# A change to a kernel

A Trainium2 kernel in raw Bass. Each change is traced through the code before it is run; then its result is given, and at the end why.

## The inputs

The reference program's inputs, by name, type and shape:

~~~text
x: float32 [6250, 256]
src: int32 [206250]
dst: int32 [206250]
L0_gnn_W: float32 [256, 64]
L0_gnn_Wl: float32 [4, 64]
L0_gnn_Wr: float32 [4, 64]
L0_gnn_b: float32 [64]
L0_mix_t: float32 [4]
L0_mix_w_qkv: float32 [256, 384]
L0_mix_mem_kv: float32 [2, 4, 32, 4]
L0_mix_w_out: float32 [128, 256]
L0_mix_b_out: float32 [256]
L0_mix_g_out: float32 [256]
L0_mix_g_pre: float32 [256]
L0_ffn_router_w: float32 [8, 256]
L0_ffn_w1: float32 [8, 256, 256]
L0_ffn_b1: float32 [8, 256]
L0_ffn_w2: float32 [8, 256, 256]
L0_ffn_b2: float32 [8, 256]
~~~

## The kernel

This version passes the check below. Parts that the changes do not touch are left out, as marked.

~~~python
import concourse.bass as bass
from concourse import mybir
from contextlib import ExitStack
ALU = mybir.AluOpType
ACT = mybir.ActivationFunctionType
AX = mybir.AxisListType
F32 = mybir.dt.float32
I32 = mybir.dt.int32
U32 = mybir.dt.uint32
P = 128
LN_EPS = 1e-5
TINY = 1e-12
ROW_BITS = 7
NODE_BITS = 13
PAD_NODE = (1 << NODE_BITS) - 1
KEY_BASE = 0x20000000
def make_plan(levels):
    plan = []
    for k in range(1, ROW_BITS + 1):
        plan += [("plain", "A", k, j) for j in range(k - 1, -1, -1)]
    for k in range(ROW_BITS + 1, levels + 1):
        plan.append(("enter", "B", k, k - 1))
        plan += [("plain", "B", k, j) for j in range(k - 2, ROW_BITS - 1, -1)]
        plan.append(("enter", "A", k, ROW_BITS - 1))
        plan += [("plain", "A", k, j) for j in range(ROW_BITS - 2, -1, -1)]
    return plan
def inner(x, w, part):
    v = x[:, part[0]:part[1], :].rearrange("p t (g b l) -> p (t g) b l", b=2, l=w)
    return v[:, :, 0, :], v[:, :, 1, :]
def directed(x, w, a, d, part):
    v = x[:, part[0]:part[1], :].rearrange("p t (g d a b l) -> p (t g) d a b l", d=2, a=a, b=2, l=w)
    return v[:, :, d, :, 0, :], v[:, :, d, :, 1, :]
def outer(x, u, nb):
    n = nb // (2 * u) * (2 * u)
    pairs = []
    if n:
        v = x[:, 0:n, :].rearrange("p (q b u) m -> p q b (u m)", b=2, u=u)
        pairs.append((v[:, :, 0, :], v[:, :, 1, :]))
    left = nb - n - u
    if left > 0:
        pairs.append((x[:, n:n + left, :], x[:, n + u:nb, :]))
        return pairs, (n + left, n + u)
    return pairs, (n, nb)
# ... lines 44 to 58 left out
        def pick(x, d):
            v = x[:, 0:12, :].rearrange("p (q d b) m -> p q d b m", d=2, b=2)
            return v[:, :, d, 0, :], v[:, :, d, 1, :]
# ... lines 62 to 68 left out
def run(eng, n, unroll, head, body):
    end = head + (n - head) // unroll * unroll
    for i in range(head):
        body(i, i % unroll)
    if end > head:
        with eng.Fori(0, (end - head) // unroll) as turn:
            for u in range(unroll):
                body(turn * unroll + (head + u), (head + u) % unroll)
    for i in range(end, n):
        body(i, i % unroll)
def after(eng, sem, i, lag, per=1):
    if isinstance(i, int) and i < lag:
        return
    eng.wait_ge(sem, (i - lag + 1) * per)
def bcast(ap, axis, n):
    v = ap.unsqueeze(axis)
    shape = list(v.shape)
    shape[axis] = n
    return v.broadcast_to(shape)
def gps_layer(nc, x, src, dst, W, Wl, Wr, gnn_b, w_qkv, mem_kv, w_out, b_out, g_out, g_pre,
              router_w, w1, b1, w2, b2, out):
    N, D = x.shape
    E = src.shape[0]
    HD, C = Wl.shape
    _, MH, MD, MEM = mem_kv.shape
    HID = MH * MD
    NE, _, F = w1.shape
    T = -(-N // P)
    TAIL = N - (T - 1) * P
    SCALE = float(MD) ** -0.5
    KC = D // P
    TS = 7
    NS = T // TS
    PARTS = ((0, 2), (2, 5), (5, 7))
    SLOTS = [(2 * TS * P * (b - a) + NE * (P - 1)) // P for a, b in PARTS]
    SLOT0 = [sum(SLOTS[:p]) for p in range(len(PARTS))]
    NSLOT = sum(SLOTS)
    assert T == TS * NS and HID == P and D == HD * C and F == D
    BLK = P * P
    NB = -(-E // BLK)
    LEVELS = (NB * BLK - 1).bit_length()
    assert NB == 13 and LEVELS == 18 and N <= PAD_NODE
    FULL = (NB - 1) * BLK
    ROWS = (E - FULL) // P
    REST = E - FULL - ROWS * P
    HALVES = ((0, 8), (8, NB))
    GT = 2
    GE = GT * P
    RING = 8
    HOTS = 8
    NG = (E + T * (GE - 1)) // GE
    GW = C + HD
    RW = D + HD
    GC = -(-NG // P)
# ... lines 123 to 125 left out
    table_d = nc.dram_tensor("gather_table", (T * P, GW), F32).ap()
    sorted_d = nc.dram_tensor("sorted_edges", (NB * BLK * 2,), F32).ap()
    groups_d = nc.dram_tensor("group_table", (2, P * GC), I32).ap()
    bases_d = nc.dram_tensor("group_bases", (P * GC,), F32).ap()
    slots_d = [nc.dram_tensor(f"slot_rows{p}", (n * P, D), F32).ap() for p, n in enumerate(SLOTS)]
    expert_d = [nc.dram_tensor(f"expert_rows{p}", (n * P, D), F32).ap() for p, n in enumerate(SLOTS)]
    with ExitStack() as ctx:
        def sb(name, shape, dt=F32):
            return ctx.enter_context(nc.sbuf_tensor(name, shape, dt))
        def sem(name):
            return ctx.enter_context(nc.semaphore(name))
        ps = ctx.enter_context(nc.psum_tensor("ps", [P, 8, 512], F32))
        ident = sb("ident", [P, P])
        ones = sb("ones", [P, P])
        lane = sb("lane", [P, P])
        lane_i = sb("lane_i", [P, P], I32)
        row_i = sb("row_i", [P, 1], I32)
        rowf = sb("rowf", [P, 1])
        sign7 = sb("sign7", [P, 1])
        eps_t = sb("eps_t", [P, 1])
        base = sb("base", [P, T, D])
        mv = sb("mv", [P, T, 2])
        rstd = sb("rstd", [P, T])
        rstd1 = sb("rstd1", [P, T])
        nmr = sb("nmr", [P, T])
        rsc = sb("rsc", [P, T])
        tmpT = sb("tmpT", [P, T])
        el_all = sb("el_all", [P, T, HD + 1])
        big = sb("big", [P, T * RW])
        kv = big[:, 0:T * 2 * HID].rearrange("p (t c) -> p t c", t=T)
        att = big[:, 0:T * D].rearrange("p (t c) -> p t c", t=T)
        acc = big[:, :].rearrange("p (t c) -> p t c", t=T)
        n_sort = NB * P
        A_Q, A_TB = 0, T * HID
        A_E = A_TB + T * GW
        A_K = A_E + 2 * n_sort
        A_END1 = A_K + 3 * n_sort
        A_W1, A_W2 = 0, NE * KC * F
        A_B = A_W2 + NE * KC * D
        A_F = A_B + 2 * NE * D
        A_END2 = max(A_F + TS * D + 18 * D, A_END1 + P * GC)
        A_G = A_K
        arena = sb("arena", [P, max(A_END1, A_END2)])
        q_all = arena[:, A_Q:A_TB].rearrange("p (t c) -> p t c", t=T)
        tb = arena[:, A_TB:A_E].rearrange("p (t c) -> p t c", t=T)
        src_i = arena[:, A_E:A_E + n_sort].bitcast(I32).rearrange("p (t l) -> p t l", t=NB)
# ... lines 172 to 178 left out
        b2_b = arena[:, A_B + NE * D:A_F].rearrange("p (e f) -> p e f", e=NE)
        low = arena[:, A_F:A_F + TS * D].rearrange("p (t c) -> p t c", t=TS)
        def pages(first, n):
            return [arena[:, A_F + (TS + first + i) * D:A_F + (TS + first + i + 1) * D] for i in range(n)]
        slot_y, hidT, slot_o, tokT = pages(0, 4), pages(4, 2), pages(6, 3), pages(9, 3)
        back = [arena[:, A_F + i * 2 * D:A_F + (i + 1) * 2 * D].rearrange("p (c d) -> p c d", c=2) for i in range(3)]
# ... lines 185 to 192 left out
        assert P * GC <= A_END2 - A_END1 and A_G + GT * (RING * GW + (HOTS + 2) * P + 2 * RW) <= A_END1
        wcat = sb("wcat", [P, KC, GW + HD + 3 * HID])
        CQ = GW + HD
        wlr = sb("wlr", [2 * HD, C])
        wlrT = sb("wlrT", [C, 2 * HD])
        gpre_t = sb("gpre_t", [P, KC])
        wout_s = sb("wout_s", [P, D])
        rows_b = sb("rows_b", [P, 2, D])
        gnnb_t = sb("gnnb_t", [P, C])
        mk_t = sb("mk_t", [P, 2, MEM])
        rw_s = sb("rw_s", [NE, D])
# ... lines 204 to 226 left out
        DLAG, PLAG = 5, 1
        trow = sb("trow", [3, P * GC + RING], I32)
        kd = [sb(f"kd{i}", [P, GT, 2]) for i in range(RING)]
        def ring(start, n, width):
            return [arena[:, start + i * GT * width:start + (i + 1) * GT * width].rearrange("p (c w) -> p c w", c=GT) for i in range(n)]
# ... lines 232 to 273 left out
        s_base = sem("s_base")
# ... lines 275 to 305 left out
        s_pd = sem("s_pd")
# ... lines 307 to 309 left out
        s_fill = sem("s_fill")
        s_eexp = sem("s_eexp")
        s_sd = sem("s_sd")
        s_y = sem("s_y")
# ... lines 314 to 320 left out
        s_sy = [sem(f"s_sy{i}") for i in range(len(slot_y))]
        s_sTp = sem("s_sTp")
        s_sT = sem("s_sT")
        s_h = sem("s_h")
# ... lines 325 to 335 left out
        at = {}
        def sl(i, n=1):
            return slice(i, i + n) if isinstance(i, int) else bass.ds(i, n)
        NW = 14
        FIRST = 1
        assert RING * GE <= FIRST * BLK
        EARLY = 30
        LATE = [(EARLY, 39), (39, T)]
        COUNTS = [0, 0, 13, 8, 12, 16]
        assert sum(COUNTS) == T
        CTX = [(0, 21), (21, T)]
        ROWS_AT = 6
        CHUNKS = [(0, 11), (11, 24), (24, 38), (38, T)]
        assert (LEVELS - ROW_BITS) == ROWS_AT + len(CHUNKS) + 1
        pd = [0]
        seen = {}
        def part_of(j):
            return max(p for p in range(len(PARTS)) if SLOT0[p] <= j)
        def stores_before(q, j):
            return 16 * len(range(q, j, len(slot_o)))
        LATE_ST = NS - 1
        AT = {"elu": 0, "x2": 1, "stats": 2, "sd": 3, "rstd": 4, "max": 5, "y": 5, "lexp": 6, "turn": 6, "top": 7, "copy": 7, "logits": 8,
              "add": 9, "max6": 16, "lexp6": 17, "top6": 18, "rank": 20, "slots": 21}
        MERGE = {}
        for t in range(PARTS[0][0] * TS, PARTS[0][1] * TS):
            MERGE[SLOT0[1] + 10 + 2 * t] = t
        for t in range(PARTS[1][0] * TS, PARTS[1][1] * TS):
            MERGE[SLOT0[2] + 9 + (t - PARTS[1][0] * TS) * 5 // 4] = t
        LAG = 4
        assert max(MERGE) < NSLOT + LAG and len(MERGE) == PARTS[1][1] * TS and NS == 7
        def merged_by(s):
            return [t for q, t in MERGE.items() if q == s - 3 and t % TS == TS - 1]
        def gathered(g, u):
            return (g - u) * (16 * GT // RING) + 16 * GT
        def loaded(g, u):
            return (g - u) * (16 // RING) + 16
        def blocks_of(eng, row, g):
            return nc.values_load_multi_w_load_instructions(
                trow[row:row + 1, sl(g, RING)], engines=[eng.engine], min_val=0, max_val=T - 1,
                skip_runtime_bounds_check_because="DVE clamps the block to T - 1 where it works the table out, and the rest of the row is zero")[1]
        def experts_of(eng, j):
            return nc.values_load_multi_w_load_instructions(
                expert[0:1, j:j + 8], engines=[eng.engine], min_val=0, max_val=NE - 1,
                skip_runtime_bounds_check_because="DVE clamps the expert to NE - 1 where it works the table out, and the rest of the row is zero")[1]
        @block.vector
        def _(dve):
            n = [0]
            def step(ins, name=None):
                ins.then_inc(s_step, 1)
                n[0] += 1
                if name:
                    at[name] = n[0]
                dve.wait_ge(s_step, n[0])
# ... lines 389 to 395 left out
            step(dve.tensor_scalar(sign7[:, :], sign7[:, :], 2.0, -1.0, ALU.mult, ALU.add))
            step(dve.memset(el_all[:, :, HD:HD + 1], 1e30), "const")
            dve.wait_ge(s_once, 1)
            small = ps[:, 4, :]
            dve.tensor_copy(wT[:, :, :], small[0:C, 0:KC * P].rearrange("p (k n) -> p k n", k=KC))
            dve.tensor_copy(wlrT[:, :], small[0:C, KC * P:KC * P + 2 * HD])
            o = KC * P + 2 * HD
            dve.tensor_copy(rwT[:, :, :], small[:, o:o + KC * NE].rearrange("p (k e) -> p k e", k=KC))
            o += KC * NE
            step(dve.tensor_copy(gpre_t[:, :], small[:, o:o + KC]), "small")
            for k in range(KC):
                step(dve.tensor_scalar(wcat[:, k, CQ:], wcat[:, k, CQ:], gpre_t[:, k:k + 1], None, ALU.mult))
            dve.wait_ge(s_once, 2)
            step(dve.tensor_copy(wcat[:, :, C:CQ], ps[:, 5, 0:KC * 2 * HD].rearrange("p (k h) -> p k h", k=KC)), "wcat")
            dve.wait_ge(s_xl, 16 * 5)
            for t in range(T):
                ins = dve.bn_stats(stats[:, t, :], base[:, t, :])
            step(ins)
            for t in range(T):
                ins = dve.bn_aggr(mv[:, t, :], stats[:, t, :])
            step(ins, "mv")
            dve.wait_ge(s_aonce, 1)
            step(dve.reciprocal(rstd[:, :], tmpT[:, :]))
            step(dve.scalar_tensor_tensor(out=nmr[:, :], in0=mv[:, :, 0], scalar=-1.0, in1=rstd[:, :], op0=ALU.mult, op1=ALU.mult), "nmr")
            step(dve.tensor_scalar(rstd1[:, :], rstd[:, :], 1.0, None, ALU.add))
            step(dve.tensor_tensor(tmpT[:, :], mv[:, :, 1], rstd[:, :], ALU.mult))
            step(dve.tensor_tensor(tmpT[:, :], tmpT[:, :], rstd[:, :], ALU.mult), "norm2")
            dve.wait_ge(s_aonce, 2)
            step(dve.tensor_scalar(tmpT[:, :], tmpT[:, :], TINY, None, ALU.max))
            step(dve.reciprocal(rsc[:, :], tmpT[:, :]))
            step(dve.tensor_scalar(rsc[:, :], rsc[:, :], float(D) ** 0.5, None, ALU.mult), "rsc")
            q4 = q_all[:, :, :].rearrange("p t (h d) -> p (t h) d", h=MH)
            def attention(level, place):
                piece = (level, place)
                if piece == (2, 0):
                    dve.wait_ge(s_kv, T)
                    step(dve.tensor_reduce(kmaxp[:, :], kv[:, 0:T - 1, 0:HID].rearrange("p t c -> p c t"), AX.X, ALU.max))
                    step(dve.tensor_tensor(kmaxp[0:TAIL, :], kmaxp[0:TAIL, :], kv[0:TAIL, T - 1, 0:HID], ALU.max), "kmaxp")
                if piece == (2, 1):
                    dve.wait_ge(s_once, 3)
                    step(dve.tensor_reduce(kmx[:, 0:1], ps[:, 4, 0:P], AX.X, ALU.max))
                    step(dve.tensor_reduce(kmx[:, 1:2], mk_t[:, 0, :], AX.X, ALU.max))
                    step(dve.tensor_tensor(kmx[:, 0:1], kmx[:, 0:1], kmx[:, 1:2], ALU.max))
                    step(dve.tensor_scalar(kmx[:, 2:3], kmx[:, 0:1], -1.0, None, ALU.mult), "nkmx")
                    dve.wait_ge(s_base, T)
                    step(dve.tensor_scalar(kdiag[:, :], ident[:, :], kmx[:, 0:1], None, ALU.mult), "kdiag")
                if piece == (2, 2):
                    dve.wait_ge(s_once, 4)
                    step(dve.tensor_copy(kmaxb[:, :], ps[:, 5, 0:P]), "kmaxb")
                if piece == (2, 3):
                    step(dve.tensor_reduce(qst[:, 0, :], q4, AX.X, ALU.max), "qmax")
                if piece == (3, 0):
                    dve.wait_ge(s_once, 5)
# ... lines 449 to 500 left out
            for kind, side, k, j in plan:
# ... lines 502 to 508 left out
                if kind == "plain" and j >= 2 * ROW_BITS:
                    dve.wait_ge(s_key, m)
                    reads, lone = outer(a, 1 << (j - 2 * ROW_BITS), NB)
                    for (al, ah), (bl, bh) in zip(reads, outer(b, 1 << (j - 2 * ROW_BITS), NB)[0]):
                        dve.tensor_tensor(bl, al, ah, ALU.min).then_inc(s_key, 1)
                        dve.tensor_tensor(bh, al, ah, ALU.max).then_inc(s_key, 1)
                        m += 2
                    dve.tensor_copy(b[:, lone[0]:lone[1], :], a[:, lone[0]:lone[1], :]).then_inc(s_key, 1)
                    m += 1
                    done = [m, m]
                elif kind == "plain":
                    w = 1 << (j if side == "A" else j - ROW_BITS)
                    for h, part in enumerate(HALVES):
# ... lines 522 to 526 left out
                        for (al, ah), (bl, bh), up in views:
                            dve.tensor_tensor(bl, al, ah, ALU.min if up else ALU.max).then_inc(s_key, 1)
                            dve.tensor_tensor(bh, al, ah, ALU.max if up else ALU.min).then_inc(s_key, 1)
                            m += 2
                        done[h] = m
# ... lines 532 to 568 left out
            def logit(g, u, part):
# ... lines 570 to 572 left out
                if part == 0:
                    dve.wait_ge(s_el, g + 1)
                    dve.wait_ge(s_gat[u], gathered(g, u))
                    dve.tensor_tensor(zz[0], pz[:, :, 0:HD], gat[u][:, :, C:GW], ALU.add).then_inc(s_z, 1)
                if part == 1:
                    dve.wait_ge(s_z, g * 3 + 1)
                    dve.scalar_tensor_tensor(out=zz[1], in0=zz[0], scalar=0.2, in1=zz[0], op0=ALU.mult, op1=ALU.max).then_inc(s_z, 1)
                if part == 2:
                    dve.wait_ge(s_z, g * 3 + 2)
                    dve.tensor_tensor(zz[2], pz[:, :, HD:HD + 1].broadcast_to([P, GT, HD]), zz[1], ALU.min).then_inc(s_z, 1)
            def one_hot(g, u):
                dve.wait_ge(s_loc, g + 1)
                after(dve, s_agg, g, HOTS)
                dve.tensor_tensor(hot[u % HOTS][:, :, :], bcast(plane, 1, GT), bcast(loc[u % 2][:, :], 2, P), ALU.is_equal).then_inc(s_hot, 1)
            def weigh(g, u):
                par = u % 2
                dve.wait_ge(s_e, g + 1)
                e4 = bcast(pw, 3, C)
                x4 = bcast(gat[u][:, :, 0:C], 2, HD)
                dve.tensor_tensor(wx[par][:, :, 0:D].rearrange("p c (h d) -> p c h d", h=HD), x4, e4, ALU.mult).then_inc(s_wx, 1)
            def add_up(g, par, b):
                dve.wait_ge(s_agg, g + 1)
                if isinstance(g, int) and g == 0:
                    dve.wait_ge(s_zero, 2)
                after(dve, s_acc, g, 1)
                dve.tensor_tensor(acc[:, bass.ds(b, 1), :], ps[:, 4 + par:5 + par, 0:RW], acc[:, bass.ds(b, 1), :], ALU.add).then_inc(s_acc, 1)
            def group(g, u):
                now = g if isinstance(g, int) else NG // 2
                thinks = 2 <= now < NG + 2
                if u == 0:
                    home[0] = blocks_of(dve, 1, g)
                if thinks:
                    logit(g - 2, (u - 2) % RING, 0)
                if now < NG:
                    one_hot(g, u)
                if thinks:
                    logit(g - 2, (u - 2) % RING, 1)
                if 5 <= now < NG + 5:
                    add_up(g - 5, (u - 5) % 2, home[0][u])
                if thinks:
                    logit(g - 2, (u - 2) % RING, 2)
                if 3 <= now < NG + 3:
                    weigh(g - 3, (u - 3) % RING)
            run(dve, NG, RING, RING, group)
            for g in range(NG, NG + 5):
                group(g, g % RING)
            dve.wait_ge(s_acc, NG)
            def did(ins, name=None):
                ins.then_inc(s_pd, 1)
                pd[0] += 1
                if name:
                    seen[name] = pd[0]
                dve.wait_ge(s_pd, pd[0])
            dn = [den[:, k_, :].rearrange("p (t h) -> p t h", t=TS) for k_ in range(2)]
            def tiles(st):
                return slice(st * TS, st * TS + TS)
            def average(st):
                rows = acc[:, tiles(st), :]
                heads = rows[:, :, 0:D].rearrange("p t (h d) -> p t h d", h=HD)
                did(dve.tensor_scalar(dn[0], rows[:, :, D:RW], TINY, None, ALU.max))
                did(dve.reciprocal(dn[1], dn[0]))
                did(dve.tensor_tensor(heads, heads, bcast(dn[1], 3, C), ALU.mult))
                did(dve.tensor_tensor(heads, heads, bcast(bcast(gnnb_t[:, :], 1, HD), 1, TS), ALU.add))
                did(dve.tensor_scalar(low, rows[:, :, 0:D], 0.0, None, ALU.min), ("neg", st))
            def elu(st):
                rows = acc[:, tiles(st), 0:D]
                dve.wait_ge(s_eexp, st + 1)
                did(dve.scalar_tensor_tensor(out=rows, in0=rows, scalar=0.0, in1=low, op0=ALU.max, op1=ALU.add), ("elu", st))
            def residual(st):
                x2 = base[:, tiles(st), :]
                did(dve.scalar_tensor_tensor(out=x2, in0=acc[:, tiles(st), 0:D], scalar=-1.0, in1=x2, op0=ALU.add, op1=ALU.add))
            def moments(st):
                for t in range(TS):
                    ins = dve.bn_stats(st2[:, t, :], base[:, st * TS + t, :])
                did(ins)
                for t in range(TS):
                    ins = dve.bn_aggr(mv2[:, st * TS + t, :], st2[:, t, :])
                did(ins, ("mv", st))
            def scales(st):
                r = tiles(st)
                dve.wait_ge(s_sd, st + 1)
                did(dve.reciprocal(ln2[:, 1, r], ln2[:, 0, r]))
                did(dve.tensor_scalar(ln2[:, 3, r], ln2[:, 1, r], 1.0, None, ALU.add))
                did(dve.scalar_tensor_tensor(out=ln2[:, 2, r], in0=mv2[:, r, 0], scalar=-1.0, in1=ln2[:, 1, r], op0=ALU.mult, op1=ALU.mult), ("nmr", st))
            r3 = [rt[:, k_, :].rearrange("p (t e) -> p t e", t=TS) for k_ in range(3)]
            logits = ps[:, 7, 0:TS * NE].rearrange("p (t e) -> p t e", t=TS)
            def most(st):
                dve.wait_ge(s_lg, (st + 1) * TS)
                did(dve.tensor_reduce(rs[:, 0, :], logits, AX.X, ALU.max))
                did(dve.tensor_tensor(r3[0], logits, bcast(rs[:, 0, :], 2, NE), ALU.subtract), ("lsub", st))
            def best(st, part=None):
                r = tiles(st)
                if part != 1:
                    dve.wait_ge(s_lexp, st + 1)
                    did(dve.tensor_reduce(rs[:, 1, :], r3[1], AX.X, ALU.add))
                    did(dve.reciprocal(rs[:, 2, :], rs[:, 1, :]))
                    did(dve.tensor_tensor(r3[2], r3[1], bcast(rs[:, 2, :], 2, NE), ALU.mult))
                    for t in range(TS):
                        ins = dve.max(top[:, t, :], r3[2][:, t, :])
                    did(ins)
                    for t in range(TS):
                        ins = dve.max_index(topi[:, t, :], top[:, t, :], r3[2][:, t, :])
                    did(ins)
                if part != 0:
                    did(dve.tensor_copy(topf[:, :, 0:2], topi[:, :, 0:2]))
                    did(dve.tensor_tensor(rs[:, 3, :], top[:, :, 0], top[:, :, 1], ALU.add))
                    did(dve.tensor_scalar(rs[:, 3, :], rs[:, 3, :], TINY, None, ALU.max))
                    did(dve.reciprocal(rs[:, 0, :], rs[:, 3, :]))
                    did(dve.tensor_tensor(share[:, r, :], top[:, :, 0:2], bcast(rs[:, 0, :], 2, 2), ALU.mult))
                    for c in range(2):
                        did(dve.tensor_tensor(chosen[:, c, r, :], bcast(lane[:, 0:NE], 1, TS), topf[:, :, c:c + 1].broadcast_to([P, TS, NE]), ALU.is_equal))
                    did(dve.tensor_tensor(taken[:, r, :], chosen[:, 0, r, :], chosen[:, 1, r, :], ALU.add), ("taken", st))
            def ranks(p):
# ... lines 686 to 734 left out
            def add_b1(j, e):
                dve.wait_ge(s_h, j + 1)
                if j >= 2:
                    dve.wait_ge(s_gTp, j - 1)
                dve.tensor_tensor(hid[j % 2][:, :].unsqueeze(1), ps[:, 1 + j % 2:2 + j % 2, 0:D], b1_b[:, bass.ds(e, 1), :], ALU.add).then_inc(s_hb, 1)
            def add_b2(j, e):
                r = j % len(slot_o)
                dve.wait_ge(s_o, j + 1)
                if j >= len(slot_o):
                    dve.wait_ge(s_so[r], 16 * (j // len(slot_o)))
                dve.tensor_tensor(slot_o[r].unsqueeze(1), ps[:, 4 + j % 2:5 + j % 2, 0:D], b2_b[:, bass.ds(e, 1), :], ALU.add).then_inc(s_ob, 1)
            def merge(t):
                r = t % len(back)
                row = base[:, t, :]
                dve.wait_ge(s_yadd, t // TS + 1)
                dve.wait_ge(s_back[r], 32 * (t // len(back) + 1))
                did(dve.scalar_tensor_tensor(out=row, in0=back[r][:, 0, :], scalar=share[:, t, 0:1], in1=row, op0=ALU.mult, op1=ALU.add))
                dve.scalar_tensor_tensor(out=row, in0=back[r][:, 1, :], scalar=share[:, t, 1:2], in1=row, op0=ALU.mult, op1=ALU.add).then_inc(s_comb, 1)
            named = {}
            L = LATE_ST
# ... lines 755 to 789 left out
        def _(pe):
# ... lines 791 to 807 left out
            def turn_x(i, u):
                pe.wait_ge(s_xn, i + 1)
                after(pe, s_xT, i, 2)
                for k in range(KC):
                    ins = pe.transpose(ps[:, 4 + u, k * P:k * P + P], xn[u][:, k * P:k * P + P], ident[:, :])
                ins.then_inc(s_xTp, 1)
            def project(i, u):
                pe.wait_ge(s_xT, i + 1)
                after(pe, s_kv, i, 2)
                for k in range(KC):
                    ins = pe.matmul(ps[:, 6 + u, 0:CQ + 3 * HID], xnT[u][:, k, :], wcat[:, k, :], start=(k == 0), stop=(k == KC - 1))
                ins.then_inc(s_proj, 1)
            def tile(i, u):
                turn_x(i, u)
                if not (isinstance(i, int) and i == 0):
                    project(i - 1, 1 - u)
            run(pe, EARLY, 2, 4, tile)
            def turn_q(t):
                if t >= 2:
                    pe.wait_ge(s_qT, t - 1)
                pe.transpose(ps[:, 6 + t % 2, 0:P], q_all[:, t, :], ident[:, :]).then_inc(s_qTp, 1)
            def mix(t):
                pe.wait_ge(s_qT, t + 1)
                if t >= 2:
                    pe.wait_ge(s_arow, t - 1)
                pe.matmul(ps[:, 4 + t % 2, 0:D], qT[t % 2], mixw[:, :], start=True, stop=False)
                pe.matmul(ps[:, 4 + t % 2, 0:D], ones[0:1, :], rows_b[0:1, 0, :], start=False, stop=True).then_inc(s_mixp, 1)
# ... lines 835 to 885 left out
            def turn_hot(g, u):
                par = u % 2
                pe.wait_ge(s_hot, g + 1)
                after(pe, s_hT, g, 2)
                for c in range(GT):
                    ins = pe.transpose(ps[:, par, c * P:c * P + P], hot[u % HOTS][:, c, :], ident[:, :])
                ins.then_inc(s_hTp, 1)
            def aggregate(g, u):
                par = u % 2
                pe.wait_ge(s_wx, g + 1)
                after(pe, s_acc, g, 2)
                for c in range(GT):
                    ins = pe.matmul(ps[:, 4 + par, 0:RW], hot[u % HOTS][:, c, :], wx[par][:, c, :], start=(c == 0), stop=(c == GT - 1))
                ins.then_inc(s_agg, 1)
            home = [None]
            def spread_el(g, u, b):
                par = u % 2
                pe.wait_ge(s_hT, g + 1)
                after(pe, s_z, g, 2, 3)
                for c in range(GT):
                    ins = pe.matmul(ps[:, 2 + par, c * (HD + 1):(c + 1) * (HD + 1)], hotT[par][:, c, :],
                                    el_all[:, bass.ds(b, 1), :].rearrange("p a h -> p (a h)"), start=True, stop=True)
                ins.then_inc(s_el, 1)
            def group(g, u):
                now = g if isinstance(g, int) else NG // 2
                if u == 0:
                    home[0] = blocks_of(pe, 2, g)
                if 4 <= now < NG + 4:
                    aggregate(g - 4, (u - 4) % RING)
                if 1 <= now < NG + 1:
                    spread_el(g - 1, (u - 1) % RING, home[0][u])
                if now < NG:
                    turn_hot(g, u)
# ... lines 919 to 921 left out
            def turn(t):
                pe.wait_ge(s_y, t + 1)
                if t:
                    pe.wait_ge(s_yT, t)
                for k in range(KC):
                    ins = pe.transpose(ps[:, 6, k * P:k * P + P], acc[:, t, k * P:k * P + P], ident[:, :])
                ins.then_inc(s_yTp, 1)
            def route(t):
                pe.wait_ge(s_yT, t + 1)
                st, c = t // TS, t % TS
                if c == 0 and st:
                    pe.wait_ge(s_pd, seen[("lsub", st - 1)])
                    for p in range(len(PARTS)):
                        if ("ranked", p) in seen and PARTS[p][1] <= st:
                            pe.wait_ge(s_pd, seen[("ranked", p)])
                for k in range(KC):
                    ins = pe.matmul(ps[:, 7, c * NE:(c + 1) * NE], tokT[t % len(tokT)][:, k * P:k * P + P], rwT[:, k, :], start=(k == 0), stop=(k == KC - 1))
                ins.then_inc(s_lg, 1)
            def count_up(p):
                pe.wait_ge(s_pd, seen[("taken", PARTS[p][1] - 1)])
                t0, t1 = PARTS[p][0] * TS, PARTS[p][1] * TS
                w_ = (t1 - t0) * NE
                rows = taken[:, t0:t1, :].rearrange("p t e -> p (t e)")
                pe.matmul(ps[:, 7, 0:w_], ltri[:, :], rows, start=True, stop=True)
                pe.matmul(ps[:, 7, 256:256 + w_], ones[:, :], rows, start=True, stop=True).then_inc(s_rank, 1)
            for st in range(NS - 1):
                for p in range(len(PARTS) - 1):
# ... lines 949 to 955 left out
            def turn_slot(j):
                r = j % len(slot_y)
                pe.wait_ge(s_sy[r], 16 * (j // len(slot_y) + 1))
                if j:
                    pe.wait_ge(s_sT, j)
                for k in range(KC):
                    ins = pe.transpose(ps[:, 0, k * P:k * P + P], slot_y[r][:, k * P:k * P + P], ident[:, :])
                ins.then_inc(s_sTp, 1)
            def hidden(j, e):
                pe.wait_ge(s_sT, j + 1)
                if j >= 2:
                    pe.wait_ge(s_hb, j - 1)
                for k in range(KC):
                    ins = pe.matmul(ps[:, 1 + j % 2, 0:F], slot_T[j % 2][:, k, :], w1_s[:, bass.ds(e, 1), k, :].rearrange("p a f -> p (a f)"), start=(k == 0), stop=(k == KC - 1))
                ins.then_inc(s_h, 1)
            def turn_hidden(j):
                pe.wait_ge(s_g, j + 1)
                if j:
                    pe.wait_ge(s_gT, j)
                for k in range(KC):
                    ins = pe.transpose(ps[:, 3, k * P:k * P + P], hid[j % 2][:, k * P:k * P + P], ident[:, :])
                ins.then_inc(s_gTp, 1)
            def outward(j, e):
                pe.wait_ge(s_gT, j + 1)
                if j >= 2:
                    pe.wait_ge(s_ob, j - 1)
                for k in range(KC):
                    ins = pe.matmul(ps[:, 4 + j % 2, 0:D], hidT[j % 2][:, k * P:k * P + P], w2_s[:, bass.ds(e, 1), k, :].rearrange("p a f -> p (a f)"), start=(k == 0), stop=(k == KC - 1))
                ins.then_inc(s_o, 1)
# ... lines 985 to 994 left out
                if s < NSLOT:
                    turn_slot(s)
                if 1 <= s < NSLOT + 1:
                    if (s - 1) % 8 == 0:
                        named.update(zip(range(s - 1, s + 7), experts_of(pe, s - 1)))
                    hidden(s - 1, named[s - 1])
                if 2 <= s < NSLOT + 2:
                    turn_hidden(s - 2)
                if 3 <= s < NSLOT + 3:
                    outward(s - 3, named[s - 3])
        @block.scalar
        def _(act):
            act.wait_ge(s_step, at["mv"])
            act.activation(tmpT[:, :], mv[:, :, 1], ACT.Sqrt, bias=eps_t[:, 0:1]).then_inc(s_aonce, 1)
            act.wait_ge(s_step, at["norm2"])
            act.activation(tmpT[:, :], tmpT[:, :], ACT.Sqrt, scale=float(D)).then_inc(s_aonce, 1)
            act.wait_ge(s_step, at["rsc"])
            def normalise(i, u):
                after(act, s_xTp, i, 2)
                row = base[:, i, :] if isinstance(i, int) else base[:, sl(i), :].rearrange("p a c -> p (a c)")
                act.activation(xn[u][:, :], row, ACT.Identity, bias=nmr[:, sl(i)], scale=rstd[:, sl(i)]).then_inc(s_xn, 1)
                act.activation(row, row, ACT.Identity, bias=nmr[:, sl(i)], scale=rstd1[:, sl(i)]).then_inc(s_base, 1)
            def copy_xT(i, u):
                act.wait_ge(s_xTp, i + 1)
                after(act, s_proj, i, 2)
                act.activation(xnT[u][:, :, :], ps[:, 4 + u, 0:D].rearrange("p (k n) -> p k n", k=KC), ACT.Copy).then_inc(s_xT, 1)
            def store(i, u):
                act.wait_ge(s_proj, i + 1)
                proj = ps[:, 6 + u:7 + u, :]
                act.activation(tb[:, sl(i), :], proj[:, :, 0:GW], ACT.Copy)
                act.activation(el_all[:, sl(i), 0:HD], proj[:, :, GW:CQ], ACT.Copy)
                act.activation(q_all[:, sl(i), :], proj[:, :, CQ:CQ + HID], ACT.Copy, scale=rsc[:, sl(i)])
                act.activation(kv[:, sl(i), :], proj[:, :, CQ + HID:CQ + 3 * HID], ACT.Copy, scale=rsc[:, sl(i)]).then_inc(s_kv, 1)
            def tile(i, u):
                now = i if isinstance(i, int) else T // 2
                if now < T:
                    normalise(i, u)
                if 1 <= now < T + 1:
                    copy_xT(i - 1, 1 - u)
                if 2 <= now:
                    store(i - 2, u)
            run(act, EARLY, 2, 2, tile)
            def count_sources(blocks):
                for b in blocks:
                    if b:
                        act.wait_ge(s_cnt, b)
                    act.activation(junk, src_i, ACT.Sign, bias=nthr[:, b:b + 1], accum_out=cnt[:, b:b + 1]).then_inc(s_cnt, 1)
            def copy_qT(t):
                act.wait_ge(s_qTp, t + 1)
                if t >= 2:
                    act.wait_ge(s_mixp, t - 1)
                act.activation(qT[t % 2], ps[:, 6 + t % 2, 0:P], ACT.Copy).then_inc(s_qT, 1)
            def row(t):
                act.wait_ge(s_mixp, t + 1)
                act.activation(att[:, t, :], ps[:, 4 + t % 2, 0:D], ACT.Copy)
                if t:
                    act.wait_ge(s_arow, t)
                act.activation(sq[:, :], ps[:, 4 + t % 2, 0:D], ACT.Square, accum_out=ss[:, t:t + 1]).then_inc(s_arow, 1)
            def attention(piece):
# ... lines 1054 to 1057 left out
                if piece == 2:
                    act.wait_ge(s_step, at["nkmx"])
                    act.activation(mexp[:, :], mk_t[:, 0, :], ACT.Exp, bias=kmx[:, 2:3]).then_inc(s_aonce, 1)
                if piece == 3:
                    for c in range(NS):
                        act.wait_ge(s_ksub, c + 1)
                        kc = kv[:, TS * c:TS * c + TS, 0:HID]
                        act.activation(kc, kc, ACT.Exp).then_inc(s_kexp, 1)
                if piece == 4:
                    act.wait_ge(s_soft, 1)
                    act.activation(q_all[:, :, :], q_all[:, :, :], ACT.Exp).then_inc(s_aonce, 1)
                if 0 <= piece - ROWS_AT < len(CHUNKS):
                    t0, t1 = CHUNKS[piece - ROWS_AT]
# ... lines 1071 to 1075 left out
                    act.wait_ge(s_arow, t1)
                    act.activation(ss[:, t0:t1], ss[:, t0:t1], ACT.Sqrt, scale=1.0 / D).then_inc(s_aonce, 1)
            act.wait_ge(s_edges, 96)
            turns = 0
# ... lines 1080 to 1096 left out
            for n_, (c0, c1) in enumerate(((0, kept), (kept, T * RW))):
                act.wait_ge(s_scaled, 3 * (len(CHUNKS) - 1 + n_))
                act.activation(big[:, c0:c1], ones[:, 0:1].broadcast_to([P, c1 - c0]), ACT.Copy, scale=0.0).then_inc(s_zero, 1)
            def load_expert(e):
                if e == 0:
                    act.wait_ge(s_tab, 16)
                    act.wait_ge(s_qTp, T)
                act.dma_start(w1_s[:, e, :, :], w1[e].rearrange("(k p) f -> p k f", p=P)).then_inc(s_ew, 16)
                act.dma_start(w2_s[:, e, :, :], w2[e].rearrange("(k p) f -> p k f", p=P)).then_inc(s_ew, 16)
                if e == NE - 1:
                    act.wait_ge(s_srt, 16)
                    for rows, d in ((b1_b, b1), (b2_b, b2)):
                        act.dma_start(rows.rearrange("p e f -> p (e f)"), d.rearrange("e f -> (e f)").partition_broadcast(P)).then_inc(s_ew, 16)
            def weights(g, u):
                par = u % 2
                act.wait_ge(s_z, g * 3 + 3)
                after(act, s_agg, g, 2)
                after(act, s_wx, g, 1)
                z_in = zed[par][:, 2, :].rearrange("p (c h) -> p c h", c=GT)
                act.activation(pw, z_in, ACT.Exp)
                act.activation(wx[par][:, :, D:RW], z_in, ACT.Exp).then_inc(s_e, 1)
            def copy_hot(g, u):
                par = u % 2
                act.wait_ge(s_hTp, g + 1)
                after(act, s_el, g, 2)
                act.activation(hotT[par][:, :, :], ps[:, par, 0:GT * P].rearrange("p (c n) -> p c n", c=GT), ACT.Copy).then_inc(s_hT, 1)
            def locate(g, u):
                act.wait_ge(s_kd[u], loaded(g, u))
                after(act, s_hot, g, 2)
                act.activation(loc[u % 2][:, :], kd[u][:, :, 0], ACT.Identity, bias=bases[:, sl(g)]).then_inc(s_loc, 1)
            def group(g, u):
                now = g if isinstance(g, int) else NG // 2
                if now < NG:
                    locate(g, u)
                if 1 <= now < NG + 1:
                    copy_hot(g - 1, (u - 1) % RING)
                if 3 <= now < NG + 3:
                    weights(g - 3, (u - 3) % RING)
                if isinstance(g, int) and g < NE:
                    load_expert(g)
            assert NE <= RING
            act.wait_ge(s_row, 64)
            run(act, NG, RING, RING, group)
            for g in range(NG, NG + 3):
                group(g, g % RING)
            def exp_low(st):
                act.wait_ge(s_pd, seen[("neg", st)])
                act.activation(low, low, ACT.Exp).then_inc(s_eexp, 1)
            def root(st):
                r = slice(st * TS, st * TS + TS)
                act.wait_ge(s_pd, seen[("mv", st)])
                act.activation(ln2[:, 0, r], mv2[:, r, 1], ACT.Sqrt, bias=eps_t[:, 0:1]).then_inc(s_sd, 1)
            def normal(t):
                act.wait_ge(s_pd, seen[("nmr", t // TS)])
                act.activation(acc[:, t, 0:D], base[:, t, :], ACT.Identity, bias=ln2[:, 2, t:t + 1], scale=ln2[:, 1, t:t + 1]).then_inc(s_y, 1)
            def copy_turned(t):
                act.wait_ge(s_yTp, t + 1)
                if t >= len(tokT):
                    act.wait_ge(s_lg, t - len(tokT) + 1)
                act.activation(tokT[t % len(tokT)], ps[:, 6, 0:D], ACT.Copy).then_inc(s_yT, 1)
            def plus_normal(t):
                if t % TS == 0:
                    act.wait_ge(s_y, t + TS)
                ins = act.activation(base[:, t, :], base[:, t, :], ACT.Identity, bias=ln2[:, 2, t:t + 1], scale=ln2[:, 3, t:t + 1])
                if t % TS == TS - 1:
                    ins.then_inc(s_yadd, 1)
            def exp_logits(st):
                act.wait_ge(s_pd, seen[("lsub", st)])
                act.activation(rt[:, 1, :], rt[:, 0, :], ACT.Exp).then_inc(s_lexp, 1)
            exp_low(0)
            for st in range(NS - 1):
                root(st)
                if st:
# ... lines 1170 to 1177 left out
            def copy_slot(j):
                act.wait_ge(s_sTp, j + 1)
                if j >= 2:
                    act.wait_ge(s_h, j - 1)
                act.activation(slot_T[j % 2].rearrange("p k n -> p (k n)"), ps[:, 0, 0:D], ACT.Copy).then_inc(s_sT, 1)
            def gelu(j):
                act.wait_ge(s_hb, j + 1)
                act.activation(hid[j % 2][:, :], hid[j % 2][:, :], ACT.Gelu).then_inc(s_g, 1)
            def copy_hidden(j):
                act.wait_ge(s_gTp, j + 1)
                if j >= 2:
                    act.wait_ge(s_o, j - 1)
                act.activation(hidT[j % 2], ps[:, 3, 0:D], ACT.Copy).then_inc(s_gT, 1)
            first = LATE_ST * TS
            for s in range(NSLOT + LAG):
# ... lines 1193 to 1196 left out
                if 0 <= s - AT["y"] < 4:
                    for t in range(2 * (s - AT["y"]), min(TS, 2 * (s - AT["y"]) + 2)):
                        normal(first + t)
                if 0 <= s - AT["copy"] < TS:
# ... lines 1201 to 1212 left out
        def _(pool):
            pool.memset(src_i[:, NB - 1, :], PAD_NODE).then_inc(s_pad, 1)
            pool.memset(dst_i[:, NB - 1, :], 0).then_inc(s_pad, 1)
            pool.memset(trow[:, :], 0).then_inc(s_pad, 1)
            pool.memset(base[:, T - 1, :], 0.0).then_inc(s_pad, 1)
            pool.memset(ident[:, :], 0.0).then_inc(s_pad, 1)
            pool.memset(ltri[:, :], 1.0).then_inc(s_pad, 1)
            pool.memset(ones[:, :], 1.0).then_inc(s_const, 1)
            pool.iota(lane_i[:, :], [[1, P]], base=0, channel_multiplier=0).then_inc(s_const, 1)
            pool.iota(row_i[:, :], [[1, 1]], base=0, channel_multiplier=GC).then_inc(s_const, 1)
            pool.wait_ge(s_pad, 6)
            pool.affine_select(out=ltri[:, :], in_=ltri[:, :], compare_op=ALU.is_gt, fill=0.0, base=0,
                               pattern=[[1, P]], channel_multiplier=-1).then_inc(s_const, 1)
            pool.affine_select(out=ident[:, :], in_=ident[:, :], compare_op=ALU.not_equal, fill=1.0, base=0,
                               pattern=[[-1, P]], channel_multiplier=1).then_inc(s_const, 1)
            pool.wait_ge(s_step, at["kmaxb"])
            for c in range(NS):
                kc = kv[:, TS * c:TS * c + TS, 0:HID]
                pool.tensor_tensor(kc, kc, bcast(kmaxb[:, :], 1, TS), ALU.subtract).then_inc(s_ksub, 1)
            q4 = q_all[:, :, :].rearrange("p t (h d) -> p (t h) d", h=MH)
            pool.wait_ge(s_step, at["qmax"])
            pool.tensor_tensor(q4, q4, bcast(qst[:, 0, :], 2, MD), ALU.subtract).then_inc(s_soft, 1)
            pool.wait_ge(s_step, at["qrec"])
            pool.tensor_tensor(q4, q4, bcast(qst[:, 1, :], 2, MD), ALU.mult).then_inc(s_soft, 1)
            for c, (t0, t1) in enumerate(CHUNKS):
                pool.wait_ge(s_step, at[f"scale{c}"])
                rows, n_ = att[:, t0:t1, :], t1 - t0
                pool.tensor_tensor(rows, rows, bcast(tmpT[:, t0:t1], 2, D), ALU.mult).then_inc(s_scaled, 1)
                pool.wait_ge(s_scaled, 3 * c + 1)
                pool.tensor_tensor(rows, rows, bcast(rows_b[:, 1, :], 1, n_), ALU.mult).then_inc(s_scaled, 1)
                pool.wait_ge(s_scaled, 3 * c + 2)
                pool.tensor_tensor(base[:, t0:t1, :], base[:, t0:t1, :], rows, ALU.add).then_inc(s_scaled, 1)
            pool.wait_ge(s_tab, 16)
            pool.wait_ge(s_step, at["pair"])
            def gather(g, u):
                pool.wait_ge(s_kd[u], loaded(g, u))
                after(pool, s_wx, g, RING)
                pool.sem_inc(s_carry_pool, 1)
                for c in range(GT):
                    pool.indirect_dma_start(gat[u][:, c, :], None, table_d,
                                            bass.IndirectOffsetOnAxis(ap=kd[u][:, c, 1:2].bitcast(I32), axis=0)).then_inc(s_gat[u], 16)
            run(pool, NG, RING, RING, gather)
            pool.wait_ge(s_fill, 16 * len(PARTS))
            for p, (a, b) in enumerate(PARTS):
                pool.wait_ge(s_pd, seen[("slots", p)])
                pool.wait_ge(s_y, b * TS)
                for t in range(a * TS, b * TS):
                    for c in range(2):
                        pool.indirect_dma_start(slots_d[p], bass.IndirectOffsetOnAxis(ap=slot_i[:, t, c:c + 1], axis=0),
                                                acc[:, t, 0:D], None).then_inc(s_scat[p], 16)
            pool.wait_ge(s_pd, seen[("elu", NS - 1)])
            for p, (a, b) in enumerate(PARTS):
                for q, r in enumerate(s_so):
                    pool.wait_ge(r, stores_before(q, SLOT0[p] + SLOTS[p]))
                for t in range(a * TS, b * TS):
                    r = t % len(back)
                    if t >= len(back):
                        pool.wait_ge(s_comb, t - len(back) + 1)
                    for c in range(2):
                        pool.indirect_dma_start(back[r][:, c, :], None, expert_d[p],
                                                bass.IndirectOffsetOnAxis(ap=slot_i[:, t, c:c + 1], axis=0)).then_inc(s_back[r], 16)
        @block.sync
        def _(sp):
            loads = [(wcat[:, k, 0:C], W[k * P:k * P + P, :]) for k in range(KC)]
            loads += [(wcat[:, k, CQ:], w_qkv[k * P:k * P + P, :]) for k in range(KC)]
            loads += [(wlr[0:HD, :], Wr), (wlr[HD:2 * HD, :], Wl), (rw_s[:, :], router_w), (wout_s[:, :], w_out)]
            loads += [(gpre_r[:, :], g_pre.rearrange("(k p) -> k p", p=P))]
            loads += [(mk_t[:, a, :], mem_kv[a].rearrange("h d m -> (h d) m")) for a in range(2)]
            for dst_, src_ in loads:
                sp.dma_start(dst_, src_).then_inc(s_w, 16)
            sp.dma_start(rows_b[:, 0, :], b_out.partition_broadcast(P)).then_inc(s_w, 16)
            sp.dma_start(rows_b[:, 1, :], g_out.partition_broadcast(P)).then_inc(s_w, 16)
            sp.dma_start(gnnb_t[:, :], gnn_b.partition_broadcast(P)).then_inc(s_w, 16)
            sp.wait_ge(s_pad, 6)
            xm = x[0:(T - 1) * P, :].rearrange("(t p) c -> p t c", p=P)
            for c in range(4):
                sp.dma_start(base[:, 12 * c:12 * c + 12, :], xm[:, 12 * c:12 * c + 12, :]).then_inc(s_xl, 16)
            sp.dma_start(base[0:TAIL, T - 1, :], x[(T - 1) * P:N, :]).then_inc(s_xl, 16)
            for buf, d in ((src_i, src), (dst_i, dst)):
                sp.dma_start(buf[:, 0:NB - 1, :], d[0:FULL].rearrange("(t m l) -> m t l", m=P, l=P)).then_inc(s_edges, 16)
# ... lines 1293 to 1295 left out
            sp.wait_ge(s_step, at["nought"])
            for p, n_ in enumerate(SLOTS):
                sp.dma_start(slots_d[p].rearrange("(j p) c -> p j c", p=P), bcast(nought, 1, n_)).then_inc(s_fill, 16)
            sp.wait_ge(s_kv, T)
            sp.dma_start(table_d.rearrange("(t p) c -> p t c", p=P), tb).then_inc(s_tab, 16)
# ... lines 1301 to 1328 left out
            def store_out(t0, t1):
                sp.wait_ge(s_comb, t1)
                if t1 < T:
                    rows = out[0:(T - 1) * P, :].rearrange("(t p) c -> p t c", p=P)
                    sp.dma_start(rows[:, t0:t1, :], base[:, t0:t1, :]).then_inc(s_out, 16)
                else:
                    assert t0 == T - 1
                    sp.dma_start(out[(T - 1) * P:N, :], base[0:TAIL, T - 1, :]).then_inc(s_out, 16)
                stores[0] += 1
            def load_slot(j):
                r = j % len(slot_y)
                if j in SLOT0:
                    p = SLOT0.index(j)
                    sp.wait_ge(s_scat[p], 32 * TS * (PARTS[p][1] - PARTS[p][0]))
                if j >= len(slot_y):
                    sp.wait_ge(s_sTp, j - len(slot_y) + 1)
                p = part_of(j)
                o = (j - SLOT0[p]) * P
                sp.dma_start(slot_y[r], slots_d[p][o:o + P, :]).then_inc(s_sy[r], 16)
            def store_slot(j):
                r = j % len(slot_o)
                sp.wait_ge(s_ob, j + 1)
                p = part_of(j)
                o = (j - SLOT0[p]) * P
                sp.dma_start(expert_d[p][o:o + P, :], slot_o[r]).then_inc(s_so[r], 16)
# ... lines 1354 to 1369 left out
_INS = ["x", "src", "dst", "L0_gnn_W", "L0_gnn_Wl", "L0_gnn_Wr", "L0_gnn_b", "L0_mix_w_qkv", "L0_mix_mem_kv", "L0_mix_w_out",
        "L0_mix_b_out", "L0_mix_g_out", "L0_mix_g_pre", "L0_ffn_router_w", "L0_ffn_w1", "L0_ffn_b1", "L0_ffn_w2", "L0_ffn_b2"]
_OUTS = [((6250, 256), "float32")]
def kernel(**inputs):
# ... lines 1374 to 1379 left out
    for name in _INS:
        a = _np.ascontiguousarray(inputs[name])
        arrays[f"in_{name}_dram"] = a
        args.append(nc.dram_tensor(f"in_{name}_dram", a.shape, _mybir.dt.from_np(a.dtype), kind="ExternalInput").ap())
    for i, (shape, dtype) in enumerate(_OUTS):
        dt = _mybir.dt.from_np(_np.dtype(dtype))
        args.append(nc.dram_tensor(f"out_{i}_dram", shape, dt, kind="ExternalOutput").ap())
# ... lines 1387 to 1390 left out
~~~

## The check

Each version is built for the chip and then run in the instruction-level simulator with its race detector on. The run must end, and the outputs must be finite and agree with the reference within bounds. A version can fail by a data race, a semaphore race, a deadlock, NaN or inf, wrong values, a read of memory that it has not written, or a refusal by the build. The simulator fills memory that was never written with NaN and refuses most reads of bytes that still belong to an earlier tile.

## Change 1, to the kernel above

~~~diff
--- before.py
+++ after.py
@@ -147,6 +147,7 @@
         mv = sb("mv", [P, T, 2])
         rstd = sb("rstd", [P, T])
         rstd1 = sb("rstd1", [P, T])
+        nmr1 = sb("nmr1", [P, T])
         nmr = sb("nmr", [P, T])
         rsc = sb("rsc", [P, T])
         tmpT = sb("tmpT", [P, T])
@@ -363,6 +364,8 @@
             MERGE[SLOT0[2] + 9 + (t - PARTS[1][0] * TS) * 5 // 4] = t
         LAG = 4
         assert max(MERGE) < NSLOT + LAG and len(MERGE) == PARTS[1][1] * TS and NS == 7
+        def pace(p, n):
+            return (0, n * 7 // 10, SLOTS[0] - 3 + n * 3 // 2)[p]
         def merged_by(s):
             return [t for q, t in MERGE.items() if q == s - 3 and t % TS == TS - 1]
         def gathered(g, u):
@@ -418,6 +421,7 @@
             step(dve.reciprocal(rstd[:, :], tmpT[:, :]))
             step(dve.scalar_tensor_tensor(out=nmr[:, :], in0=mv[:, :, 0], scalar=-1.0, in1=rstd[:, :], op0=ALU.mult, op1=ALU.mult), "nmr")
             step(dve.tensor_scalar(rstd1[:, :], rstd[:, :], 1.0, None, ALU.add))
+            step(dve.tensor_scalar(nmr1[:, :], nmr[:, :], -1.0, None, ALU.add))
             step(dve.tensor_tensor(tmpT[:, :], mv[:, :, 1], rstd[:, :], ALU.mult))
             step(dve.tensor_tensor(tmpT[:, :], tmpT[:, :], rstd[:, :], ALU.mult), "norm2")
             dve.wait_ge(s_aonce, 2)
@@ -632,15 +636,13 @@
                 did(dve.tensor_scalar(dn[0], rows[:, :, D:RW], TINY, None, ALU.max))
                 did(dve.reciprocal(dn[1], dn[0]))
                 did(dve.tensor_tensor(heads, heads, bcast(dn[1], 3, C), ALU.mult))
-                did(dve.tensor_tensor(heads, heads, bcast(bcast(gnnb_t[:, :], 1, HD), 1, TS), ALU.add))
-                did(dve.tensor_scalar(low, rows[:, :, 0:D], 0.0, None, ALU.min), ("neg", st))
+                did(dve.tensor_tensor(heads, heads, bcast(bcast(gnnb_t[:, :], 1, HD), 1, TS), ALU.add), ("avg", st))
             def elu(st):
-                rows = acc[:, tiles(st), 0:D]
                 dve.wait_ge(s_eexp, st + 1)
-                did(dve.scalar_tensor_tensor(out=rows, in0=rows, scalar=0.0, in1=low, op0=ALU.max, op1=ALU.add), ("elu", st))
+                did(dve.scalar_tensor_tensor(out=low, in0=low, scalar=1.0, in1=base[:, tiles(st), :], op0=ALU.min, op1=ALU.add))
             def residual(st):
                 x2 = base[:, tiles(st), :]
-                did(dve.scalar_tensor_tensor(out=x2, in0=acc[:, tiles(st), 0:D], scalar=-1.0, in1=x2, op0=ALU.add, op1=ALU.add))
+                did(dve.scalar_tensor_tensor(out=x2, in0=acc[:, tiles(st), 0:D], scalar=0.0, in1=low, op0=ALU.max, op1=ALU.add), ("x2", st))
             def moments(st):
                 for t in range(TS):
                     ins = dve.bn_stats(st2[:, t, :], base[:, st * TS + t, :])
@@ -1013,7 +1015,7 @@
                 after(act, s_xTp, i, 2)
                 row = base[:, i, :] if isinstance(i, int) else base[:, sl(i), :].rearrange("p a c -> p (a c)")
                 act.activation(xn[u][:, :], row, ACT.Identity, bias=nmr[:, sl(i)], scale=rstd[:, sl(i)]).then_inc(s_xn, 1)
-                act.activation(row, row, ACT.Identity, bias=nmr[:, sl(i)], scale=rstd1[:, sl(i)]).then_inc(s_base, 1)
+                act.activation(row, row, ACT.Identity, bias=nmr1[:, sl(i)], scale=rstd1[:, sl(i)]).then_inc(s_base, 1)
             def copy_xT(i, u):
                 act.wait_ge(s_xTp, i + 1)
                 after(act, s_proj, i, 2)
@@ -1140,8 +1142,10 @@
             for g in range(NG, NG + 3):
                 group(g, g % RING)
             def exp_low(st):
-                act.wait_ge(s_pd, seen[("neg", st)])
-                act.activation(low, low, ACT.Exp).then_inc(s_eexp, 1)
+                act.wait_ge(s_pd, seen[("avg", st)])
+                if st:
+                    act.wait_ge(s_pd, seen[("x2", st - 1)])
+                act.activation(low, acc[:, st * TS:st * TS + TS, 0:D], ACT.Exp).then_inc(s_eexp, 1)
             def root(st):
                 r = slice(st * TS, st * TS + TS)
                 act.wait_ge(s_pd, seen[("mv", st)])
@@ -1258,9 +1262,12 @@
                 pool.wait_ge(s_y, b * TS)
                 for t in range(a * TS, b * TS):
                     for c in range(2):
+                        begun = pace(p, 2 * (t - a * TS) + c)
+                        if begun:
+                            pool.wait_ge(s_sTp, begun)
                         pool.indirect_dma_start(slots_d[p], bass.IndirectOffsetOnAxis(ap=slot_i[:, t, c:c + 1], axis=0),
                                                 acc[:, t, 0:D], None).then_inc(s_scat[p], 16)
-            pool.wait_ge(s_pd, seen[("elu", NS - 1)])
+            pool.wait_ge(s_pd, seen[("x2", NS - 1)])
             for p, (a, b) in enumerate(PARTS):
                 for q, r in enumerate(s_so):
                     pool.wait_ge(r, stores_before(q, SLOT0[p] + SLOTS[p]))
~~~

### Trace

1. The hunks, in the diff's order.
 - New SBUF tensor `nmr1` [P, T], F32, T = 49: 196 bytes per partition.
 - New Python helper `pace(p, n)`, which returns thresholds.
 - DVE writes `nmr1` = nmr - 1, one more `s_step` step.
 - `average`: the `low` write is gone and the bias add is named "avg". `elu` now writes `low` from `low` and `base`. `residual` writes `base` from `acc` and `low`, named "x2".
 - ACT `normalise`: bias `nmr1` in the write of `base`.
 - ACT `exp_low`: reads `acc`, writes `low`, waits "avg" and "x2" of st-1.
 - Pool scatters: waits on `s_sTp` by `pace`. The wait before the back gathers moves from "elu" to "x2".

2. `nmr1`. Is it written before it is read? The step sits after the "nmr" step and before "norm2" and "rsc". ACT passes `act.wait_ge(s_step, at["rsc"])` before `normalise`, and `step` waits for its own count after every instruction. `at` records n[0] as it runs, so the extra step shifts all later names together. The operand is an SBUF [P, 1] pointer, legal as a bias. Closed.

3. The arithmetic. Base becomes x*(rstd+1) + nmr - 1. Then `low` = min(exp(a), 1) + base, and x2 = max(a, 0) + `low`. For a > 0 this gives a + 1 + base, for a < 0 exp(a) + base. With the -1 already in base, both equal the old residual plus ELU. An exp of a large a would be capped by the min; `a` is a weighted average plus bias, so no overflow is indicated. `xn` still uses `nmr`, so the projections do not change. Does `base` get its attention rows before `elu` reads it? ACT zeroes the second part of `big` after `s_scaled` reaches 3 * 4 = 12, and DVE waits `s_zero` 2 at its first `add_up`. That covers all four chunks. Closed.

4. `low` memory. Its first write is now by ACT. With D = 256, `low` spans TS * D = 1792 words from A_F, over the end of the former edge buffer, the former `gat` ring and the start of the hot ring. ACT waits "avg" of stage 0. DVE reaches that after `dve.wait_ge(s_acc, NG)`, and each `add_up` waited `s_agg`. TensorE matmuls complete in program order, by the Trainium skill's PSUM page, so its reads of the hot ring are finished; `gat` is read by DVE itself, before "avg". Closed.

5. `low` between stages. Can ACT overwrite `low` of st-1 while DVE reads it? The last reader is `residual(st-1)`, and `act.wait_ge(s_pd, seen[("x2", st - 1)])` covers it. `elu(st)` waits `s_eexp` st + 1. The stage order on DVE is partly in omitted lines, but the slot-phase table has elu 0, x2 1, stats 2. The `acc` read in `exp_low` and in `residual` comes before `normal` writes `acc`, since "nmr" follows "mv" and "x2". For `back`, which overlaps `low`, Pool now waits on "x2" of stage 6, the true last reader. Closed by that wait.

6. Constants for `pace`. `PARTS` = (0,2), (2,5), (5,7). The assert `NE <= RING` gives NE at most 8; take 8. SLOTS[0] = (3584 + 1016) // 128 = 35, SLOTS[1] = 6392 // 128 = 49, SLOTS[2] = 35. SLOT0 = [0, 35, 84], NSLOT = 119. The difference used below does not depend on NE, since both numbers contain SLOTS[0] once.

7. `pace`, p = 0: always 0, so no wait. For p = 1, n runs 0 to 41: 41 * 7 // 10 = 28. `turn_slot(27)` makes `s_sTp` 28. Slots 0 to 27 lie in part 0, whose scatters are all issued already. Can the p = 1 waits be met? Slot 27 needs `s_scat[0]` only, and the first merge is later than iteration 28. Closed.

8. `pace`, p = 2: n runs 0 to 27. First: 35 - 3 + 0 = 32. Middle, n = 13: 32 + 19 = 51. Last, n = 27: 32 + 40 = 72. Slot 71 is in part 1 (35 to 83), so its rows come from part 1's scatters, already issued. As for data alone, 72 is reachable. The question is whether any engine on the way to 72 waits for later Pool work.

9. Pool order: all scatters of p = 0, 1, 2, then `pool.wait_ge(s_pd, seen[("x2", NS - 1)])`, then the gathers into `back`, which increment `s_back`. So `s_back[0]` stays 0 until `s_sTp` has reached 72 and the n = 27 scatter is issued.

10. Who waits on `s_back`? `merge(t)`: `dve.wait_ge(s_back[r], 32 * (t // len(back) + 1))`. When does it run? `MERGE[SLOT0[1] + 10 + 2 * t] = t` puts merge(0) at key 45, merge(1) at 47, merge(13) at 71. The assert `max(MERGE) < NSLOT + LAG` (118 < 123) shows that the keys are turns of the slot loop. The DVE loop body is left out, but this table and assert place the merges there. DVE therefore stops near turn 45 on `s_back[0]` >= 32, with `add_b1` done for about 46 slots at most.

11. How far does PE get with DVE stopped? `hidden(j, e)` waits `s_hb` >= j - 1. With `s_hb` = 46, hidden(47) passes and hidden(48) stops. It is called in PE turn 49 after `turn_slot(49)`, so `s_sTp` is at most 50. `copy_slot` also waits `s_h`, and `turn_slot` waits `s_sT`, so ACT cannot run past that either. The value 72 needs 22 more slots; a shift of a few turns in the hidden loop does not close that gap.

12. The cycle: Pool waits for `s_sTp` near 51 and beyond (n = 13 onwards), PE waits `s_hb`, DVE waits `s_back[0]`, and Pool would issue that gather only after its scatters. Was it absent before? Then the scatters of part 2 needed only "slots" (turn 21) and `s_y` 49, both well before turn 45, and the back gathers for t = 0 needed only the stores of slots 0 to 34. Only the new waits make the circle.

13. Could SP or another queue release it? SP issues loads and stores only, and its `merged_by` output stores wait for `s_comb`, which itself comes from merges. Nothing else increments `s_back`. The suspicion stands.

14. Weighing. The ELU rewrite and its buffers close. The pacing of part 2 places thresholds up to 72 ahead of gathers that turn 45 needs, on every schedule. The forecast is a deadlock in the slot phase, before any output is compared. The remaining doubt is the omitted DVE loop that places `merge`.

Verdict before the run: it deadlocks (chance of passing: 8 in 100).

### Result

The version deadlocked.

~~~text
DeadlockException: Deadlock detected!
simulate(): machine quiescent with 8 timeline(s) still parked — deadlock:
  Core 0: DVE waits for PL, PL waits for PE, PE waits for ACT, ACT waits for DVE.
  The program has branches, so an instruction said to be still to come may never run.
  Core 0: DVE is stuck at I-3753 (TensorScalarPtr, kernel.py:753): s_back0 (Sem193) is 0 and must be >= 32. PL I-15777 (DMACopy, kernel.py:1279) would add 16, but comes 37 instructions after I-15705, where PL is stuck; 17 more instructions would add to it.
  Core 0: PL is stuck at I-15705 (RegisterMove, just before kernel.py:1268): s_sTp (Sem181) is 47 and must be >= 48. PE I-9428 (Matmult, kernel.py:964) would add 1, but comes 10 instructions after I-9406, where PE is stuck; 71 more instructions would add to it.
  Core 0: PE is stuck at I-9406 (EventSemaphore, just before kernel.py:978): s_g (Sem185) is 44 and must be >= 45. ACT I-14536 (Activation, kernel.py:1189) would add 1, but ACT is stuck at it; 74 more instructions would add to it.
  Core 0: ACT is stuck at I-14536 (Activation, kernel.py:1189): s_hb (Sem184) is 44 and must be >= 45. DVE I-3758 (TensorTensor, kernel.py:741) would add 1, but comes 4 instructions after I-3753, where DVE is stuck; 74 more instructions would add to it.
  Core 0: SP is stuck at I-16729 (DMACopy, kernel.py:1360): s_ob (Sem189) is 42 and must be >= 43. DVE I-3769 (TensorTensor, kernel.py:747) would add 1, but comes 7 instructions after I-3753, where DVE is stuck; 76 more instructions would add to
~~~

## Trying a fix

Step 12 holds: `s_back0` is 0 of 32 on DVE, `s_sTp` 47 of 48 on PL, `s_g` 44 of 45 on PE, `s_hb` 44 of 45 on ACT. The message's SP line is cut. Part 2 of `pace` must end at 47 or below.

~~~diff
--- before.py
+++ after.py
@@ -366,5 +366,5 @@
         assert max(MERGE) < NSLOT + LAG and len(MERGE) == PARTS[1][1] * TS and NS == 7
         def pace(p, n):
-            return (0, n * 7 // 10, SLOTS[0] - 3 + n * 3 // 2)[p]
+            return (0, n * 7 // 10, SLOTS[0] - 3 + n // 2)[p]
         def merged_by(s):
             return [t for q, t in MERGE.items() if q == s - 3 and t % TS == TS - 1]
~~~

Part 2 now waits for 32 up to 32 + 27 // 2 = 45, and the run reached 47 with DVE parked at its first merge. Pool can therefore finish the scatters and start the gathers into `back`. Part 1 still ends at 28. No space or counter total changes. What remains is a fault that the deadlock hid: a race on `low` against `back`, or wrong values from the rewritten ELU. Both were traced as closed, so passing is likely. Chance of passing: 88 in 100.

The patched version passed the check.

The pass confirms that thresholds of at most 45 let Pool finish the scatters and serve the merges; it was not run on a chip. The one-line patch cures the fault and keeps the ELU rewrite and every paced scatter. It gives up part of the intended delay: the last part 2 scatter waits for 45 instead of 72, so those scatters may be issued earlier. The margin below 47 rests on where `merge(0)` stands in the DVE loop, whose lines are left out. The try's "Step 12 holds" is true of the circle as a whole; two of that step's details are false, as the hindsight shows.

## Why change 1 failed

A wait on a consumer's progress in an in-order queue is safe only if the consumer can reach the count without anything that the same queue issues later. The code decides it: Pool's program puts every `back` gather after all scatters, and `MERGE[SLOT0[1] + 10 + 2 * t] = t` fixes the turn at which DVE needs the first gather. Before the change the merge stood in the same turn, but Pool's scatters had no `s_sTp` waits. A chip would hang too; the Trainium skill's page "Debugging Trainium Hangs" lists unsatisfiable semaphore waits as a cause.

The trace in hindsight. The forecast was right; steps 9 and 10 name the gather and the merge that close the cycle. Step 10's "about 46 slots at most" is loose: `s_hb` stood at 44. Step 11's "With `s_hb` = 46" is false (44), and "hidden(48) stops" names the wrong stop: PE stopped earlier at `turn_hidden(44)`, on `s_g` >= 45, with `s_sTp` 47, so 25 short of 72, not 22. Step 12's "near 51 and beyond (n = 13 onwards)" is false: Pool stuck at 48, n = 11. Its "PE waits `s_hb`" is false: PE waits `s_g`, and ACT waits `s_hb`. Its "needed only the stores of slots 0 to 34" leaves out Pool's wait on "elu" of the last stage, which the table puts at turn 0, so the conclusion stands. The placement of `merge` rested on the left-out DVE loop, and the message confirms it. NE = 8 was assumed; 44 + 1 + 74 = 119 slots confirms it. Step 4's ring layout rested on left-out lines.

To carry over. When waits on a consumer's progress are added to an in-order queue, check for each wait that the consumer can reach its threshold without anything that the same queue issues after that wait. Here all `back` gathers come after the last scatter, so the largest `pace` value, which is the last, has to be compared with how far PE gets while DVE is held at the first `merge`.
